# A change to a kernel

A Trainium2 kernel in raw Bass. Each change is traced through the code before it is run; then its result is given, and at the end why.

## The inputs

The reference program's inputs, by name, type and shape:

~~~text
x: float32 [16, 256, 256]
ctx_1024: float32 [16, 256, 256]
L0_attn_Wqkv: float32 [256, 768]
L0_attn_Wproj: float32 [256, 256]
L0_attn_lambda_q1: float32 [128]
L0_attn_lambda_k1: float32 [128]
L0_attn_lambda_q2: float32 [128]
L0_attn_lambda_k2: float32 [128]
L0_xattn_w_q: float32 [256, 256]
L0_xattn_w_k: float32 [256, 256]
L0_xattn_w_v: float32 [256, 256]
L0_xattn_w_o: float32 [256, 256]
L0_xattn_b_o: float32 [256]
L0_ffn_sg_w: float32 [512, 256]
L0_ffn_su_w: float32 [512, 256]
L0_ffn_sd_w: float32 [256, 512]
L0_ffn_router_w: float32 [8, 256]
L0_ffn_routing_bias: float32 [8]
L0_ffn_wg: float32 [8, 512, 256]
L0_ffn_wu: float32 [8, 512, 256]
L0_ffn_wd: float32 [8, 256, 512]
L1_attn_in_proj_w: float32 [1288, 256]
L1_attn_conv_w: float32 [768, 1, 4]
L1_attn_conv_b: float32 [768]
L1_attn_norm_w: float32 [512]
L1_attn_out_proj_w: float32 [256, 512]
L1_attn_dt_bias: float32 [8]
L1_attn_A_log: float32 [8]
L1_attn_D_param: float32 [8]
L1_xattn_Wq: float32 [256, 256]
L1_xattn_bq: float32 [256]
L1_xattn_Wk: float32 [256, 256]
L1_xattn_bk: float32 [256]
L1_xattn_Wv: float32 [256, 256]
L1_xattn_bv: float32 [256]
L1_xattn_Wo: float32 [256, 256]
L1_xattn_bo: float32 [256]
L1_ffn_wi_w: float32 [1024, 256]
L1_ffn_wo_w: float32 [256, 1024]
L1_ffn_lora_As: float32 [8, 16, 256]
L1_ffn_lora_Bs: float32 [8, 1024, 16]
L1_ffn_top_k_indices: int32 [2]
L1_ffn_top_k_values: float32 [2]
~~~

## The kernel

This version passes the check below. Parts that the changes do not touch are left out, as marked.

~~~python
import math
from contextlib import ExitStack
import numpy as np
import concourse.bass as bass
import concourse.mybir as mybir
from concourse.alu_op_type import AluOpType as ALU
ACT = mybir.ActivationFunctionType
AX = mybir.AxisListType
F32 = mybir.dt.float32
F32R = mybir.dt.float32r
BF16 = mybir.dt.bfloat16
I32 = mybir.dt.int32
# ... lines 13 to 15 left out
S = 256
D = 256
QT = S // P
KT = D // P
HD = 16
# ... lines 21 to 30 left out
    def parity(self, d=0):
        return (self.c + d) % 2
    def has(self, d):
        return not isinstance(self.j, int) or 0 <= self.at(d) < self.count
    def done(self, d=0):
        if isinstance(self.j, int):
            return min(max(self.at(d) + 1, 0), self.count)
        return self.at(d) + 1
def batches(eng, body, first, last, peel_head, peel_tail, count=B):
# ... lines 40 to 81 left out
class RowNorm:
# ... lines 83 to 107 left out
    def residual(self, dve, st, d, banks, row_scale=None):
        n, p = st.done(d), st.parity(d)
        dve.wait_ge(self.y_done, n)
        dve.wait_ge(self.res_loaded[p], (st.nth(d) + 1) * 16)
        if st.has(d - 1):
            dve.wait_ge(self.out_ready, st.done(d - 1))
        for q in range(QT):
            if row_scale is None:
                last = dve.tensor_tensor(self.r[:, q, :], banks[q], self.x_res[p][:, q, :], ALU.add)
            else:
# ... lines 118 to 123 stand in the diff
        dve.wait_ge(self.stat_ready, 2 * n)
        dve.memset(self.gate[:], 0.0)
        for q in range(QT):
            dve.bn_aggr(self.mv[:, q, :], self.stats[:, q, :]).then_inc(self.mean_ready, 1)
        dve.wait_ge(self.mean_ready, 2 * n)
        dve.tensor_scalar(self.var_eps[:], self.mv[:, :, 1], EPS, None, ALU.add).then_inc(self.eps_ready, 1)
    def constants(self, pool):
# ... lines 131 to 135 left out
    def finish(self, dve, st, d):
# ... lines 137 to 140 left out
        for q in range(QT):
            last = dve.tensor_scalar(self.y_out[p][:, q, :], self.r[:, q, :], self.mv[:, q, 0:1],
                                     self.rstd[:, q:q + 1], ALU.subtract, ALU.mult)
        last.then_inc(self.out_ready, 1)
def cross_attention(nc, stage, x_in, x_out, ctx_t, weights, biases, bias_cols, consts, causal):
    H, PAIRS = 16, 8
    TERMS = 3 * HD
# ... lines 148 to 151 left out
    with ExitStack() as stack:
# ... lines 153 to 198 left out
        qk_dram = [nc.dram_tensor(f"{stage}_qk{i}", (2, TERMS, H * S), F32, kind="Internal").ap()
# ... lines 200 to 208 left out
        xT_done, xhi_ready, xlo_ready = m.sem("xT_done"), m.sem("xhi_ready"), m.sem("xlo_ready")
# ... lines 210 to 235 left out
        def _(sp):
# ... lines 237 to 248 left out
            def load_stack(st, tile):
# ... lines 250 to 252 left out
                for ab in range(2):
                    h0 = 8 * tile + 4 * ab
                    sp.dma_start(stacks[p][ab * HALF:ab * HALF + TERMS, :, 4 * tile:4 * tile + 4, :].bitcast(F32),
# ... lines 256 to 292 left out
        def _(pe):
# ... lines 294 to 306 left out
            def project(w, hi, lo, done):
                for f in range(KT):
                    for k in range(KT):
                        cols = slice(f * P, (f + 1) * P)
# ... lines 311 to 314 left out
            def rows_product(w, hi, lo, done):
                for q in range(QT):
                    for k in range(KT):
                        cols = slice(q * P, (q + 1) * P)
# ... lines 319 to 321 left out
            def project_q(st):
                pe.wait_ge(xhi_ready, st.done(3))
                pe.wait_ge(xlo_ready, st.done(3))
# ... lines 325 to 354 left out
            def max_scores(st, i):
# ... lines 356 to 365 left out
                for q in range(QT):
                    keys = P if causal and q == 0 else S
                    for ab in range(2):
                        at = slice(ab * HALF, ab * HALF + TERMS)
# ... lines 370 to 378 left out
            def scores(st, i):
# ... lines 380 to 385 left out
                for j, k in enumerate((1, 0)):
                    first_q = P if causal and k == 1 else 0
                    for ab in range(2):
                        at = slice(ab * HALF, ab * HALF + TERMS + 1)
# ... lines 390 to 393 left out
            def weighted(st, d, g):
# ... lines 395 to 400 left out
                for part in range(4):
                    k = part % 2
                    first_q = P if causal and k == 1 else 0
                    cols = slice((1 - k) * S + first_q, (2 - k) * S)
                    for quad in range(4):
                        rows = slice(32 * quad, 32 * quad + 32)
# ... lines 407 to 443 left out
        def _(act):
            act.wait_ge(consts_loaded, CONSTS * 16)
            def keep(full, done, kept, lo_ready, st, col):
# ... lines 447 to 449 left out
                if has_qkv_bias:
                    for f in range(KT):
                        last = nc.scalar.activation(full[:, f, :], misc[:, f * S:(f + 1) * S],
                                                    ACT.Identity, bias=bqk[:, col + f:col + f + 1])
                else:
                    last = nc.scalar.activation(full[:].rearrange("p k s -> p (k s)"), misc[:], ACT.Identity)
                last.then_inc(kept, 1)
            def round_high(full, split, kept, hi_ready, saved, st):
# ... lines 458 to 460 left out
                nc.scalar.activation(split[:, 0], full[:], ACT.Identity).then_inc(hi_ready, 1)
            def keep_max(st, d, tile):
# ... lines 463 to 465 left out
                nc.scalar.activation(max_row[:, tile, :], max_ps[1][0:H, 0, 0:P], ACT.Identity
                                     ).then_inc(maxT_kept, 1)
            def load_row(st, d, tile):
                p = st.parity(d)
                act.wait_ge(maxT_kept, st.at(d) * 2 + tile + 1)
                for ab in range(2):
                    at = ab * HALF + TERMS
# ... lines 473 to 484 left out
            def keep_weighted(st, d, tile):
# ... lines 486 to 488 left out
                nc.scalar.activation(comb[tile][:].rearrange("p a s -> p (a s)"), out_ps[:],
                                     ACT.Identity).then_inc(comb_ready, 1)
# ... lines 491 to 499 left out
            def body(st):
                for i in range(PAIRS):
# ... lines 502 to 515 left out
                    if i == 0 and st.has(1):
# ... lines 517 to 519 left out
                        nc.scalar.activation(v_full[:].rearrange("p q d -> p (q d)"), misc[:],
                                             ACT.Identity).then_inc(v_kept, 1)
# ... lines 522 to 527 left out
                    if st.has(3):
                        if i == 4:
                            keep(k_full, k_done, k_kept, klo_ready, st, 2)
                        if i == 5:
# ... lines 532 to 534 left out
                            nc.scalar.activation(x_hi[:].rearrange("p k s -> p (k s)"), misc[:],
                                                 ACT.Identity).then_inc(xhi_ready, 1)
# ... lines 537 to 540 left out
        def _(dve):
# ... lines 542 to 544 left out
            dve.tensor_tensor(w_lo[:], w_all[:], w_hi[:].bitcast(F32), ALU.subtract).then_inc(w_lo_ready, 1)
# ... lines 546 to 593 left out
            def body(st):
                for i in range(PAIRS):
# ... lines 596 to 599 left out
                    if i == 5 and st.has(3):
                        dve.wait_ge(xhi_ready, st.done(3))
                        dve.tensor_tensor(x_lo[:].rearrange("p k s -> p (k s)"), misc[:],
                                          x_hi[:].bitcast(F32).rearrange("p k s -> p (k s)"),
                                          ALU.subtract).then_inc(xlo_ready, 1)
# ... lines 605 to 612 left out
        def _(pool):
# ... lines 614 to 620 left out
            def split_context(st):
# ... lines 622 to 628 left out
                pool.tensor_tensor(c_lo[p][:], c_t[p][:], c_hi[p][:].bitcast(F32), ALU.subtract).then_inc(clo_ready, 1)
# ... lines 630 to 635 left out
            def part_o(st, d, tile):
# ... lines 637 to 643 left out
                pool.tensor_tensor(o_lo[:, tile, :], o_full[:, tile, :], o_hi[:, tile, :].bitcast(F32),
                                   ALU.subtract).then_inc(olo_ready, 1)
# ... lines 646 to 656 left out
            def split_low(full, split, hi_ready, lo_ready, st):
                pool.wait_ge(hi_ready, st.done(3))
                pool.tensor_tensor(split[:, 1], full[:], split[:, 0].bitcast(F32),
                                   ALU.subtract).then_inc(lo_ready, 1)
# ... lines 661 to 686 left out
def self_attention(nc, stage, x_in, x_out, weights, w_out, lambdas, coef_parts, lambda_init, consts, aside):
    H, PAIRS, TILES, JQ, JK, GROUPS = 32, 16, 4, 32, 8, 8
    TERMS = 3 * HD
# ... lines 690 to 693 left out
    with ExitStack() as stack:
# ... lines 695 to 697 left out
        wo_hi = m.sb("wo_hi", [P, 6, D], F32R)
# ... lines 699 to 762 left out
        xT_done, xhi_ready, xlo_ready = m.sem("xT_done"), m.sem("xhi_ready"), m.sem("xlo_ready")
# ... lines 764 to 854 left out
        def _(pe):
# ... lines 856 to 884 left out
            def project_q(st, part):
                if part == 0:
                    if st.has(-1):
                        pe.wait_ge(r_ready, st.done(-1))
                    pe.wait_ge(xhi_ready, st.done(3))
                    pe.wait_ge(xlo_ready, st.done(3))
# ... lines 891 to 910 left out
            def output_2(st):
                if st.has(3):
                    pe.wait_ge(xlo_ready, st.done(3))
# ... lines 914 to 1010 left out
        def _(act):
# ... lines 1012 to 1025 left out
            def sort_q(st, d, tile):
# ... lines 1027 to 1031 left out
                nc.scalar.activation(q_stack[:, 4 * tile:4 * tile + 4, :].rearrange("r h (i j) -> r (h i) j", j=JQ),
                                     q_raw[p][:, :, 32 * tile:32 * tile + 32].bitcast(F32).rearrange("r j t -> r t j"),
                                     ACT.Identity).then_inc(q_sorted[tile], 1)
# ... lines 1035 to 1041 left out
            def keep_weighted(st, d, tile):
# ... lines 1043 to 1046 left out
                nc.scalar.activation(comb[tile % 2][:].rearrange("p a s -> p (a s)"), out_ps[:],
                                     ACT.Identity).then_inc(comb_ready, 1)
            def keep_q(st, part):
# ... lines 1050 to 1052 left out
                nc.scalar.activation(q_full[:, :, 2 * part:2 * part + 2, :],
                                     misc[:].rearrange("p (k a t) -> p a k t", k=2, a=2),
                                     ACT.Identity).then_inc(q_kept, 1)
            def round_q(st, part):
# ... lines 1057 to 1059 left out
                nc.scalar.activation(q_split[:, 0, :, 2 * part:2 * part + 2, :], q_full[:, :, 2 * part:2 * part + 2, :],
                                     ACT.Identity).then_inc(qhi_ready, 1)
# ... lines 1062 to 1070 left out
            def body(st):
                for i in range(PAIRS):
# ... lines 1073 to 1091 left out
                    if st.has(3):
                        if i == 0:
# ... lines 1094 to 1096 left out
                            nc.scalar.activation(x_hi[:].rearrange("p k s -> p (k s)"), misc[:],
                                                 ACT.Identity).then_inc(xhi_ready, 1)
# ... lines 1099 to 1102 left out
                        if i == 8:
# ... lines 1104 to 1106 left out
                            nc.scalar.activation(k_full[:], misc[:, 0:S], ACT.Identity).then_inc(k_kept, 1)
                        if i == 9:
# ... lines 1109 to 1111 left out
                            nc.scalar.activation(k_split[:, 0, :], k_full[:], ACT.Identity).then_inc(khi_ready, 1)
                        if i == 10:
# ... lines 1114 to 1116 left out
                            nc.scalar.activation(v_tok[:].rearrange("p q c -> p (q c)"), misc[:, 0:S],
                                                 ACT.Identity).then_inc(v_kept, 1)
                    if i == 7 and st.has(-1):
                        finish_rows(st)
                    if i == 14 and st.has(0):
# ... lines 1122 to 1124 left out
                        nc.scalar.activation(y_hi[:].rearrange("p q d -> p (q d)"), misc[:],
                                             ACT.Identity).then_inc(yhi_ready, 1)
            run(act, body)
        @block.vector
        def _(dve):
# ... lines 1130 to 1137 left out
            dve.tensor_tensor(w_lo[:], w_all, w_hi[:].bitcast(F32), ALU.subtract).then_inc(w_lo_ready, 1)
            dve.wait_ge(lam_exp_ready, 1)
            dve.tensor_tensor(lam[:, 0:1], lam_exp[:, 0:1], lam_exp[:, 1:2], ALU.subtract).then_inc(lam_step, 1)
# ... lines 1141 to 1149 left out
            dve.tensor_copy(wo_hi[:], wo_all).then_inc(w_hi_ready, 1)
            dve.wait_ge(w_hi_ready, 2)
            dve.tensor_tensor(wo_lo[:], wo_all, wo_hi[:].bitcast(F32), ALU.subtract).then_inc(w_lo_ready, 1)
# ... lines 1153 to 1193 left out
            def body(st):
                for i in range(PAIRS):
                    if st.has(1):
                        take_max(st, i)
                    if i == 1 and st.has(3):
                        dve.wait_ge(xhi_ready, st.done(3))
                        dve.tensor_tensor(x_lo[:].rearrange("p k s -> p (k s)"), misc[:],
                                          x_hi[:].bitcast(F32).rearrange("p k s -> p (k s)"),
                                          ALU.subtract).then_inc(xlo_ready, 1)
# ... lines 1203 to 1208 left out
                    if i == 15 and st.has(0):
                        dve.wait_ge(yhi_ready, st.done(0))
                        dve.tensor_tensor(y_lo[:].rearrange("p q d -> p (q d)"), misc[:],
                                          y_hi[:].bitcast(F32).rearrange("p q d -> p (q d)"),
                                          ALU.subtract).then_inc(ylo_ready, 1)
# ... lines 1214 to 1217 left out
        def _(pool):
# ... lines 1219 to 1230 left out
            def part_o(st, d, tile):
# ... lines 1232 to 1238 left out
                pool.tensor_tensor(o_lo[:, tile, :], o_full[:, b, :], o_hi[:, tile, :].bitcast(F32),
                                   ALU.subtract).then_inc(olo_ready, 1)
# ... lines 1241 to 1265 left out
            def split_q(st, part):
                pool.wait_ge(qhi_ready, 2 * st.done(3) - 1 + part)
                at = slice(2 * part, 2 * part + 2)
                pool.tensor_tensor(q_split[:, 1, :, at, :], q_full[:, :, at, :], q_split[:, 0, :, at, :].bitcast(F32),
                                   ALU.subtract).then_inc(qlo_ready, 1)
            def body(st):
                for i in range(PAIRS):
# ... lines 1273 to 1288 left out
                    if i == 11 and st.has(3):
                        pool.wait_ge(khi_ready, st.done(3))
                        pool.tensor_tensor(k_split[:, 1, :], k_full[:], k_split[:, 0, :].bitcast(F32),
                                           ALU.subtract).then_inc(klo_ready, 1)
# ... lines 1293 to 1312 left out
def expert_tiles(nc, stage, x_in, x_tiles, y_tiles, slot, weight, router, router_bias, experts_in, experts_out,
# ... lines 1314 to 1316 left out
    PAIRS = WT // 2
# ... lines 1318 to 1320 left out
    with ExitStack() as stack:
# ... lines 1322 to 1327 left out
        before, ones = table[:, 0:P], table[:, P:2 * P]
# ... lines 1329 to 1336 left out
        hit, key, rest, both, mine, place = (full(n) for n in ("hit", "key", "rest", "both", "mine", "place"))
# ... lines 1338 to 1367 left out
        u_ps = [m.ps(f"u_ps{i}") for i in range(PAIRS)]
        y_ps = [m.ps(f"y_ps{i}") for i in range(2)]
# ... lines 1370 to 1385 left out
        xT_done, xhi_ready, xlo_ready = m.sem("xT_done"), m.sem("xhi_ready"), m.sem("xlo_ready")
# ... lines 1387 to 1393 left out
        def shared(st, d=0):
            return isinstance(st.j, int) and st.at(d) < SHARED
        def sets(st, d=0):
            n = st.at(d) - SHARED + 2
            return min(max(n, 1), ROUTED + 1) if isinstance(st.j, int) else n
        def turn(st, d=0):
            return st.nth(d) - SHARED // 2 + 1
        def buffer(st, d=0):
            return 0 if shared(st, d) else 1 - st.parity(d)
        def fresh(st, d=0):
# ... lines 1404 to 1435 left out
        def _(pe):
# ... lines 1437 to 1464 left out
            def transpose_x(st):
# ... lines 1466 to 1471 left out
                if st.has(0):
                    pe.wait_ge(xlo_ready, st.done(0))
# ... lines 1474 to 1478 left out
            def expand(st, f):
                p, w, n = st.parity(0), buffer(st), st.at(0) * PAIRS + f
                if f == 0:
                    pe.wait_ge(xhi_ready, st.done(0))
                    pe.wait_ge(xlo_ready, st.done(0))
# ... lines 1484 to 1524 left out
        def _(act):
            for b in range(SCANS):
# ... lines 1527 to 1529 left out
                nc.scalar.activation(scan[b % 2][:].rearrange("p k s -> p (k s)"), g_ps[b % 2][:],
                                     ACT.Identity).then_inc(scan_kept, 1)
                if b == 7:
                    act.wait_ge(raw_loaded, 32)
                    nc.scalar.activation(in_hi[0][:], in_raw[0][:], ACT.Identity).then_inc(inhi_ready, 1)
                if b == 11:
                    nc.scalar.activation(out_hi[0][:], out_raw[0][:], ACT.Identity).then_inc(outhi_ready, 1)
# ... lines 1537 to 1543 left out
            def split_in(st):
# ... lines 1545 to 1547 left out
                nc.scalar.activation(in_hi[p][:], in_raw[p][:], ACT.Identity).then_inc(inhi_ready, 1)
            def split_out(st):
# ... lines 1550 to 1552 left out
                nc.scalar.activation(out_hi[p][:], out_raw[p][:], ACT.Identity).then_inc(outhi_ready, 1)
            def body(st):
                p = st.parity(0)
                for f in range(PAIRS):
                    if f == 0 and fresh(st, 1):
                        split_in(st)
                    if f == 1 and st.has(1):
# ... lines 1560 to 1562 left out
                        nc.scalar.activation(x_hi[1 - p][:].rearrange("p k s -> p (k s)"), xT_ps[:],
                                             ACT.Identity).then_inc(xhi_ready, 1)
# ... lines 1565 to 1568 left out
                    if st.has(0):
# ... lines 1570 to 1577 left out
                        nc.scalar.activation(h_hi[p][f][:].rearrange("p j s -> p (j s)"), h[f][:],
                                             ACT.Identity).then_inc(hhi_ready, 1)
            run(act, body)
        @block.vector
        def _(dve):
# ... lines 1583 to 1662 left out
            def lower_in(p, n):
                dve.wait_ge(inhi_ready, n)
                dve.tensor_tensor(in_lo[p][:], in_raw[p][:], in_hi[p][:].bitcast(F32),
                                  ALU.subtract).then_inc(inlo_ready, 1)
            def lower_out(p, n):
                dve.wait_ge(outhi_ready, n)
                dve.tensor_tensor(out_lo[p][:], out_raw[p][:], out_hi[p][:].bitcast(F32),
                                  ALU.subtract).then_inc(outlo_ready, 1)
# ... lines 1671 to 1689 left out
            def body(st):
# ... lines 1691 to 1693 left out
                for f in range(PAIRS):
                    if f == 1 and st.has(1):
                        dve.wait_ge(xhi_ready, st.done(1))
                        if st.has(-1):
                            dve.wait_ge(gu_done, 2 * PAIRS * st.done(-1))
                        dve.tensor_tensor(x_lo[1 - p][:].rearrange("p k s -> p (k s)"), xT_ps[:],
                                          x_hi[1 - p][:].bitcast(F32).rearrange("p k s -> p (k s)"),
                                          ALU.subtract).then_inc(xlo_ready, 1)
                        if not st.has(0):
                            score_experts()
                    if st.has(0):
# ... lines 1705 to 1710 left out
                        dve.tensor_tensor(h[f][:], u_ps[f][:], silu[f][:], ALU.mult).then_inc(h_ready, 1)
# ... lines 1712 to 1728 left out
        def _(pool):
# ... lines 1730 to 1777 left out
            def body(st):
# ... lines 1779 to 1781 left out
                for f in range(PAIRS):
                    if st.has(0):
                        n = st.at(0) * PAIRS + f
                        pool.wait_ge(hhi_ready, n + 1)
                        pool.tensor_tensor(h_lo[p][f][:].rearrange("p j s -> p (j s)"), h[f][:],
                                           h_hi[p][f][:].bitcast(F32).rearrange("p j s -> p (j s)"),
                                           ALU.subtract).then_inc(hlo_ready, 1)
# ... lines 1789 to 1791 left out
def state_space(nc, stage, y_tiles, slot, weight, routed_loaded, x_out, w_in, conv_w, conv_b, norm_w, w_out, dt_bias,
                a_log, d_cols, tri, consts):
    N_IN, NH, HP, FT = 1288, 8, 64, 4
    INNER = FT * P
    DT0 = N_IN - NH
    PAIRS = B // 2
# ... lines 1798 to 1802 left out
    with ExitStack() as stack:
        m = Memory(nc, stack, stage)
        w_hi, w_lo = m.sb("w_hi", [P, KT, N_IN], F32R), m.sb("w_lo", [P, KT, N_IN], F32R)
        wo_hi, wo_lo = m.sb("wo_hi", [P, FT, D], F32R), m.sb("wo_lo", [P, FT, D], F32R)
# ... lines 1807 to 1814 left out
        after, one_r = m.sb("after", [P, P], F32R), m.sb("one_r", [P, P], F32R)
# ... lines 1816 to 1842 left out
        wo_in = xs[:].rearrange("p i f s -> p (i f s)")[:, 0:FT * D].rearrange("p (f d) -> p f d", d=D)
# ... lines 1844 to 1846 left out
        y_ps = [m.ps(f"y_ps{i}") for i in range(2)]
# ... lines 1848 to 1853 left out
        xT_done, xhi_ready, xlo_ready = m.sem("xT_done"), m.sem("xhi_ready"), m.sem("xlo_ready")
# ... lines 1855 to 1903 left out
        def _(pe):
# ... lines 1905 to 1907 left out
            def transpose_x(b):
                pe.wait_ge(x_ready, b + 1)
                if b:
                    pe.wait_ge(xlo_ready, b)
# ... lines 1912 to 1928 left out
            def project(n, i):
# ... lines 1930 to 1933 left out
                if name == UNITS[0]:
                    pe.wait_ge(xhi_ready, 2 * jp + 2)
                    pe.wait_ge(xlo_ready, 2 * jp + 2)
# ... lines 1937 to 2011 left out
            def output(b):
                pe.wait_ge(yhi_ready, b + 1)
                pe.wait_ge(ylo_ready, 2 * b + 2)
                pe.wait_ge(xlo_ready, min(b + 5, B))
# ... lines 2016 to 2077 left out
        def _(act):
# ... lines 2079 to 2146 left out
            def split_x(b):
# ... lines 2148 to 2150 left out
                nc.scalar.activation(cols_of(x_hi[b // 2 % 2], b), xT_ps[:].rearrange("p (k s) -> p k s", s=S),
                                     ACT.Identity).then_inc(xhi_ready, 1)
            def split_y(n):
# ... lines 2154 to 2158 left out
                nc.scalar.activation(y_hi[:].rearrange("p f s -> p (f s)"), flat, ACT.Identity).then_inc(yhi_ready, 1)
# ... lines 2160 to 2227 left out
        def _(dve):
# ... lines 2229 to 2236 left out
            dve.tensor_copy(wo_hi[:], wo_in).then_inc(wo_ready, 1)
# ... lines 2238 to 2244 left out
            def moments(b, r, stats, mv, var, low, stats_there, mean_there, eps_there):
                for q in range(QT):
                    dve.bn_stats(stats[:, q, :], r[:, q, :]).then_inc(stats_there, 1)
                dve.wait_ge(stats_there, 2 * b + 2)
                dve.memset(gate[:], 0.0)
                for q in range(QT):
                    dve.bn_aggr(mv[:, q, :], stats[:, q, :]).then_inc(mean_there, 1)
                dve.wait_ge(mean_there, 2 * b + 2)
                dve.tensor_scalar(low[:], mv[:, :, 0], -1.0, None, ALU.mult)
                dve.tensor_scalar(var[:], mv[:, :, 1], EPS, None, ALU.add).then_inc(eps_there, 1)
# ... lines 2255 to 2297 left out
            def exponent_terms(n):
# ... lines 2299 to 2313 left out
                dve.tensor_tensor(a_lo[:], a[:], a_hi[:].bitcast(F32), ALU.subtract).then_inc(alo_ready, 1)
# ... lines 2315 to 2347 left out
            def residual(b):
                i, p = b % 8, b % 2
                dve.wait_ge(y_done, b + 1)
                dve.wait_ge(scale_ready, b + 1)
                if b >= 2:
                    dve.wait_ge(stored[p], b // 2 * 16)
                for q in range(QT):
                    last = dve.scalar_tensor_tensor(y_out[p][:, q, :], xT_ps[:, q * D:(q + 1) * D],
                                                    row_scale[:, q:q + 1], x[i][:, q, :], ALU.mult, ALU.add)
                last.then_inc(r_ready, 1)
            def row_moments(b):
# ... lines 2359 to 2362 left out
                moments(b, y_out[p], stats, mv[p], var[p], low[p], stat_ready, mean_ready, eps_ready)
            def skip_terms(n, blk):
# ... lines 2365 to 2369 left out
                for i in range(2):
                    f = 2 * blk + i
                    last = dve.scalar_tensor_tensor(yz[:, f, :], cols_of(xs[:, n // 2 % 2, f, :], n), dcol[:, f:f + 1],
                                                    y_ps[blk][:, i * S:(i + 1) * S], ALU.mult, ALU.add)
                last.then_inc(yd_ready, 1)
            def lower_x(b):
                dve.wait_ge(xhi_ready, b + 1)
                dve.tensor_tensor(cols_of(x_lo[b // 2 % 2], b), xT_ps[:].rearrange("p (k s) -> p k s", s=S),
                                  cols_of(x_hi[b // 2 % 2], b).bitcast(F32), ALU.subtract).then_inc(xlo_ready, 1)
# ... lines 2379 to 2382 left out
            for n in STEPS:
# ... lines 2384 to 2386 left out
                if n % 2 == 0:
# ... lines 2388 to 2402 left out
                    if late:
                        residual(n - 1)
# ... lines 2405 to 2413 left out
                else:
# ... lines 2415 to 2428 left out
                    if late:
                        residual(n - 1)
# ... lines 2431 to 2444 left out
        def _(pool):
# ... lines 2446 to 2483 left out
            def split_y(n, half):
# ... lines 2485 to 2488 left out
                f = slice(2 * half, 2 * half + 2)
                pool.tensor_tensor(y_lo[:, f, :], yz[:, f, :], y_hi[:, f, :].bitcast(F32),
                                   ALU.subtract).then_inc(ylo_ready, 1)
            def split_weights():
                pool.wait_ge(ready, 1)
                pool.tensor_tensor(w_lo[:], w_all, w_hi[:].bitcast(F32), ALU.subtract).then_inc(lo_ready, 1)
                pool.wait_ge(wo_ready, 2)
                pool.tensor_tensor(wo_lo[:], wo_in, wo_hi[:].bitcast(F32), ALU.subtract).then_inc(lo_ready, 1)
# ... lines 2497 to 2537 left out
def lora_feed_forward(nc, stage, x_in, x_out, wi, wo, lora_a, lora_b, top_idx, top_val, expert_of_row, rank_of_row,
                      consts):
    F, FT, RANK = 1024, 8, 16
    PAIRS = FT // 2
    SPAN = 2 * RANK
    TERMS = 3 * SPAN
    BLOCKS = 2 * KT
    with ExitStack() as stack:
        m = Memory(nc, stack, stage)
        w_in = m.sb("w_in", [P, KT, F])
        wo_in = m.sb("wo_in", [P, FT, D])
        a_in, b_in = m.sb("a_in", [P, D]), m.sb("b_in", [P, F])
# ... lines 2550 to 2552 left out
        wo_hi, wo_lo = m.sb("wo_hi", [P, FT, D], F32R), m.sb("wo_lo", [P, FT, D], F32R)
# ... lines 2554 to 2557 left out
        a_hi, a_lo = m.sb("a_hi", [P, KT, TERMS], F32R), m.sb("a_lo", [P, KT, TERMS], F32R)
        b_terms = m.sb("b_terms", [TERMS, F], F32R)
# ... lines 2560 to 2563 left out
        u_terms = [m.sb(f"u_terms{i}", [TERMS, S], F32R) for i in range(2)]
        z0 = [m.sb(f"z0_{i}", [P, 2 * S]) for i in range(2)]
        z1 = [m.sb(f"z1_{i}", [P, 2 * S]) for i in range(2)]
        g_full = [m.sb(f"g_full{i}", [P, 2 * S]) for i in range(2)]
        g_hi = [m.sb(f"g_hi{i}", [P, 2, S], F32R) for i in range(PAIRS)]
# ... lines 2569 to 2571 left out
        u_ps = m.ps("u_ps")
        y_ps = [m.ps(f"y_ps{q}", (P, 512)) for q in range(QT)]
        lora_loaded, w_loaded, wo_loaded = m.sem("lora_loaded"), m.sem("w_loaded"), m.sem("wo_loaded")
# ... lines 2575 to 2578 left out
        wohi_ready, wolo_ready = m.sem("wohi_ready"), m.sem("wolo_ready")
        a_done, ahi_ready, alo_ready = m.sem("a_done"), m.sem("ahi_ready"), m.sem("alo_ready")
        b_done, bhi_ready, blo_ready = m.sem("b_done"), m.sem("bhi_ready"), m.sem("blo_ready")
        x_loaded = m.sems("x_loaded")
        xT_done, xhi_ready, xlo_ready = m.sem("xT_done"), m.sem("xhi_ready"), m.sem("xlo_ready")
        u_done, uhi_ready, ulo_ready = m.sem("u_done"), m.sem("uhi_ready"), m.sem("ulo_ready")
        z_done, z0_ready, delta_done = m.sem("z_done"), m.sem("z0_ready"), m.sem("delta_done")
        z1_ready, g_ready = m.sem("z1_ready"), m.sem("g_ready")
        ghi_ready, glo_ready, out_done, y_done = (m.sem("ghi_ready"), m.sem("glo_ready"),
                                                  m.sem("out_done"), m.sem("y_done"))
        norm = RowNorm(m, x_in, x_out, y_done)
# ... lines 2590 to 2592 left out
        def block_of(n):
            return n // 2, slice(n % 2 * 512, n % 2 * 512 + 512)
        @block.sync
        def _(sp):
            sp.dma_start(a_in[:], lora_a).then_inc(lora_loaded, 16)
            sp.dma_start(b_in[:], lora_b).then_inc(lora_loaded, 16)
# ... lines 2599 to 2604 left out
            sp.dma_start(wo_in[:], wo).then_inc(wo_loaded, 16)
            sp.dma_start(val[:], top_val.partition_broadcast(P)).then_inc(val_loaded, 16)
            def body(st):
# ... lines 2608 to 2611 left out
                if st.has(-1):
                    norm.load(sp, st, -1)
                    norm.store(sp, st, -1)
            run(sp, body)
            norm.all_stored(sp)
        @block.tensor
        def _(pe):
            pe.wait_ge(lora_loaded, 5 * 16)
            pe.wait_ge(first_ready, 1)
            for n in range(BLOCKS):
                d, cols = block_of(n)
                pe.matmul(z_ps[n][:], a_in[:, d * P:(d + 1) * P], b_first[:, cols],
                          start=True, stop=True).then_inc(lora_done, 1)
            pe.wait_ge(pick_ready, 4)
            rows, signed = (t[:].rearrange("p t k r -> p (t k r)") for t in pick)
            for d in range(KT):
# ... lines 2628 to 2636 stand in the diff
                    pe.wait_ge(ident_loaded, 16)
                pe.wait_ge(x_loaded[p], (st.nth(1) + 1) * 16)
                if st.has(0):
                    pe.wait_ge(xlo_ready, st.done(0))
                for k in range(KT):
                    for q in range(QT):
# ... lines 2643 to 2657 stand in the diff
                last.then_inc(u_done, 1)
            def expand(st, f):
                p, n = st.parity(0), st.at(0) * PAIRS + f
                if f == 0:
                    if not st.has(-1):
                        pe.wait_ge(wmlo_ready, BLOCKS)
                    pe.wait_ge(xhi_ready, st.done(0))
                    pe.wait_ge(xlo_ready, st.done(0))
                if st.has(-1):
                    pe.wait_ge(z1_ready, n - 3)
                for j in range(2):
                    cols = slice((2 * f + j) * P, (2 * f + j + 1) * P)
# ... lines 2670 to 2675 left out
            def add_delta(st, f):
                p, n = st.parity(0), st.at(0) * PAIRS + f
                pe.wait_ge(z0_ready, n + 1)
                if f == 0:
                    if not st.has(-1):
                        pe.wait_ge(blo_ready, 1)
                    pe.wait_ge(ulo_ready, st.done(0))
                for j in range(2):
                    cols = slice((2 * f + j) * P, (2 * f + j + 1) * P)
                    last = pe.matmul(z_ps[f][:, j * S:(j + 1) * S], b_terms[:, cols], u_terms[p][:],
                                     start=False, stop=True, skip_group_check=True)
                last.then_inc(delta_done, 1)
            def contract(st, d, f):
                n = st.at(d) * PAIRS + f
                if f == 0 and not st.has(d - 1):
                    pe.wait_ge(wolo_ready, 1)
                    pe.wait_ge(blo_ready, 1)
                pe.wait_ge(ghi_ready, n + 1)
                pe.wait_ge(glo_ready, n + 1)
                if f == 0 and st.has(d - 1):
                    pe.wait_ge(norm.r_ready, st.done(d - 1))
                for q in range(QT):
                    cols = slice(q * P, (q + 1) * P)
                    for j in range(2):
                        last = product3(pe, y_ps[q][:, 0:D], (g_hi[f][:, j, cols], g_lo[f][:, j, cols]),
                                        (wo_hi[:, 2 * f + j, :], wo_lo[:, 2 * f + j, :]),
                                        f == 0 and j == 0, f == PAIRS - 1 and j == 1)
                last.then_inc(y_done if f == PAIRS - 1 else out_done, 1)
            def body(st):
                for f in range(PAIRS):
                    if st.has(0):
# ... lines 2707 to 2714 stand in the diff
                        contract(st, 0, f - 2)
                    if st.has(0):
                        add_delta(st, f)
            run(pe, body)
        def g_free(eng, st, f):
            if st.has(-1):
                eng.wait_ge(*((y_done, st.done(-1)) if f == PAIRS - 1
                              else (out_done, st.at(0) * (PAIRS - 1) - (PAIRS - 2) + f)))
        @block.scalar
        def _(act):
            for n in range(BLOCKS):
                d, cols = block_of(n)
                act.wait_ge(merged_ready, n + 1)
                nc.scalar.activation(wm_hi[:, d, cols], merged[:, d, cols], ACT.Identity).then_inc(wmhi_ready, 1)
# ... lines 2729 to 2740 stand in the diff
                        n = st.at(0) * PAIRS + f
                        act.wait_ge(z_done, n + 1)
# ... lines 2743 to 2759 stand in the diff
                        if st.has(-1):
# ... lines 2761 to 2766 stand in the diff
            dve.wait_ge(lora_loaded, 5 * 16)
            for k in range(2):
                dve.tensor_tensor(sel[:, k:k + 1], row_expert[:], idx[:, k:k + 1],
                                  ALU.is_equal).then_inc(sel_ready, 1)
            dve.wait_ge(sel_ready, 2)
            dve.tensor_scalar(b_first[:], b_in[:], sel[:, 0:1], None, ALU.mult).then_inc(first_ready, 1)
            for which, k, sign in ((0, 0, 1.0), (0, 1, 1.0), (1, 0, -1.0), (1, 1, 1.0)):
# ... lines 2774 to 2780 left out
            def low(n):
                d, cols = block_of(n)
                dve.wait_ge(wmhi_ready, n + 1)
                dve.tensor_tensor(wm_lo[:, d, cols], merged[:, d, cols], wm_hi[:, d, cols].bitcast(F32),
                                  ALU.subtract).then_inc(wmlo_ready, 1)
            for n in range(BLOCKS):
                merge(n)
                if n:
                    low(n - 1)
            low(BLOCKS - 1)
# ... lines 2791 to 2804 stand in the diff
                        p = st.parity(1)
                        dve.wait_ge(xhi_ready, st.done(1))
                        if st.has(-1):
                            dve.wait_ge(z_done, st.done(-1) * PAIRS)
# ... lines 2809 to 2821 stand in the diff
                        dve.wait_ge(z1_ready, n + 1)
                        if f >= 2 or st.has(-1):
                            dve.wait_ge(ghi_ready, n - 1)
                            dve.wait_ge(glo_ready, n - 1)
# ... lines 2826 to 2832 stand in the diff
        @block.gpsimd
        def _(pool):
            norm.constants(pool)
            pool.wait_ge(wohi_ready, 1)
            pool.tensor_tensor(wo_lo[:], wo_in[:], wo_hi[:].bitcast(F32), ALU.subtract).then_inc(wolo_ready, 1)
            def body(st):
                for f in range(PAIRS):
                    if st.has(0):
                        n = st.at(0) * PAIRS + f
                        pool.wait_ge(ghi_ready, n + 1)
                        g_free(pool, st, f)
                        pool.tensor_tensor(g_lo[f][:].rearrange("p j s -> p (j s)"), g_full[f % 2][:],
                                           g_hi[f][:].bitcast(F32).rearrange("p j s -> p (j s)"),
                                           ALU.subtract).then_inc(glo_ready, 1)
                    if f == 1 and st.has(-1):
                        norm.inverse_root(pool, st, -1)
# ... lines 2849 to 2949 left out
~~~

## The check

Each version is built for the chip and then run in the instruction-level simulator with its race detector on. The run must end, and the outputs must be finite and agree with the reference within bounds. A version can fail by a data race, a semaphore race, a deadlock, NaN or inf, wrong values, a read of memory that it has not written, or a refusal by the build. The simulator fills memory that was never written with NaN and refuses most reads of bytes that still belong to an earlier tile.

## Change 1, to the kernel above

~~~diff
--- before.py
+++ after.py
@@ -118,6 +118,8 @@
                 last = dve.scalar_tensor_tensor(self.r[:, q, :], banks[q], row_scale[:, q:q + 1],
                                                 self.x_res[p][:, q, :], ALU.mult, ALU.add)
         last.then_inc(self.r_ready, 1)
+    def moments(self, dve, st, d):
+        n = st.done(d)
         dve.wait_ge(self.r_ready, n)
         for q in range(QT):
             dve.bn_stats(self.stats[:, q, :], self.r[:, q, :]).then_inc(self.stat_ready, 1)
@@ -2628,9 +2630,10 @@
                 last = pe.matmul(u_ps[:, d * TERMS:(d + 1) * TERMS], a_in[:, d * P:(d + 1) * P], rows,
                                  start=True, stop=True)
             last.then_inc(a_done, 1)
-            for f in range(2):
-                last = pe.matmul(y_ps[f][0:TERMS, :], signed, b_in[:, f * 512:(f + 1) * 512], start=True, stop=True)
-            last.then_inc(b_done, 1)
+            def terms_of_b():
+                for f in range(2):
+                    last = pe.matmul(y_ps[f][0:TERMS, :], signed, b_in[:, f * 512:(f + 1) * 512], start=True, stop=True)
+                last.then_inc(b_done, 1)
             def transpose_x(st):
                 p = st.parity(1)
                 if not st.has(0):
@@ -2643,15 +2646,15 @@
                         last = pe.transpose(xT_ps[:, k * S + q * P:k * S + (q + 1) * P],
                                             x_tok[p][:, q, k * P:(k + 1) * P], ident[:])
                 last.then_inc(xT_done, 1)
-            def project_u(st):
-                p = st.parity(1)
-                if st.has(0):
-                    pe.wait_ge(ulo_ready, st.done(0))
+            def project_u(st, d):
+                p = st.parity(d)
+                if st.has(d - 1):
+                    pe.wait_ge(ulo_ready, st.done(d - 1))
                 else:
                     pe.wait_ge(ahi_ready, 1)
                     pe.wait_ge(alo_ready, 1)
-                pe.wait_ge(xhi_ready, st.done(1))
-                pe.wait_ge(xlo_ready, st.done(1))
+                pe.wait_ge(xhi_ready, st.done(d))
+                pe.wait_ge(xlo_ready, st.done(d))
                 for k in range(KT):
                     last = product3(pe, u_ps[0:TERMS, 0:S], (a_hi[:, k, :], a_lo[:, k, :]),
                                     (x_hi[p][:, k, :], x_lo[p][:, k, :]), k == 0, k == KT - 1)
@@ -2707,8 +2710,12 @@
                         expand(st, f)
                     if f == 1 and st.has(1):
                         transpose_x(st)
-                    if f == 3 and st.has(1):
-                        project_u(st)
+                        if not st.has(0):
+                            terms_of_b()
+                    if f == 3 and st.has(1) and st.has(0):
+                        project_u(st, 1)
+                    if f == 0 and st.has(0) and not st.has(-1):
+                        project_u(st, 0)
                     if f < 2 and st.has(-1):
                         contract(st, -1, f + 2)
                     if f >= 2 and st.has(0):
@@ -2729,12 +2736,16 @@
             act.wait_ge(a_done, 1)
             nc.scalar.activation(a_hi[:].rearrange("p k t -> p (k t)"), u_ps[:, 0:KT * TERMS],
                                  ACT.Identity).then_inc(ahi_ready, 1)
-            act.wait_ge(b_done, 1)
-            for f in range(2):
-                last = nc.scalar.activation(b_terms[:, f * 512:(f + 1) * 512], y_ps[f][0:TERMS, :], ACT.Identity)
-            last.then_inc(bhi_ready, 1)
-            act.wait_ge(wo_loaded, 16)
-            nc.scalar.activation(wo_hi[:], wo_in[:], ACT.Identity).then_inc(wohi_ready, 1)
+            def upper_b():
+                act.wait_ge(b_done, 1)
+                for f in range(2):
+                    last = nc.scalar.activation(b_terms[:, f * 512:(f + 1) * 512], y_ps[f][0:TERMS, :], ACT.Identity)
+                last.then_inc(bhi_ready, 1)
+            def upper_u(st, d):
+                act.wait_ge(u_done, st.done(d))
+                if st.has(d - 2):
+                    act.wait_ge(delta_done, st.done(d - 2) * PAIRS)
+                nc.scalar.activation(u_terms[st.parity(d)][:], u_ps[0:TERMS, 0:S], ACT.Identity).then_inc(uhi_ready, 1)
             def body(st):
                 for f in range(PAIRS):
                     if st.has(0):
@@ -2743,17 +2754,10 @@
                         if f >= 2 or st.has(-1):
                             act.wait_ge(g_ready, n - 1)
                         nc.scalar.activation(z0[f % 2][:], z_ps[f][:], ACT.Relu).then_inc(z0_ready, 1)
-                    if f == 3 and st.has(1):
-                        act.wait_ge(u_done, st.done(1))
-                        if st.has(-1):
-                            act.wait_ge(delta_done, st.done(-1) * PAIRS)
-                        nc.scalar.activation(u_terms[st.parity(1)][:], u_ps[0:TERMS, 0:S], ACT.Identity
-                                             ).then_inc(uhi_ready, 1)
-                    if st.has(0):
-                        act.wait_ge(g_ready, n + 1)
-                        g_free(act, st, f)
-                        nc.scalar.activation(g_hi[f][:].rearrange("p j s -> p (j s)"), g_full[f % 2][:],
-                                             ACT.Identity).then_inc(ghi_ready, 1)
+                    if f == 3 and st.has(1) and st.has(0):
+                        upper_u(st, 1)
+                    if f == 0 and st.has(0) and not st.has(-1):
+                        upper_u(st, 0)
                     if f == 1 and st.has(1):
                         p = st.parity(1)
                         act.wait_ge(xT_done, st.done(1))
@@ -2761,6 +2765,15 @@
                             act.wait_ge(z_done, st.done(-1) * PAIRS)
                         nc.scalar.activation(x_hi[p][:].rearrange("p k s -> p (k s)"), xT_ps[:],
                                              ACT.Identity).then_inc(xhi_ready, 1)
+                    if st.has(0):
+                        act.wait_ge(g_ready, n + 1)
+                        g_free(act, st, f)
+                        nc.scalar.activation(g_hi[f][:].rearrange("p j s -> p (j s)"), g_full[f % 2][:],
+                                             ACT.Identity).then_inc(ghi_ready, 1)
+                    if f == 1 and not st.has(0):
+                        upper_b()
+                        act.wait_ge(wo_loaded, 16)
+                        nc.scalar.activation(wo_hi[:], wo_in[:], ACT.Identity).then_inc(wohi_ready, 1)
             run(act, body)
         @block.vector
         def _(dve):
@@ -2791,14 +2804,20 @@
             dve.wait_ge(ahi_ready, 1)
             dve.tensor_tensor(a_lo[:].rearrange("p k t -> p (k t)"), u_ps[:, 0:KT * TERMS],
                               a_hi[:].bitcast(F32).rearrange("p k t -> p (k t)"), ALU.subtract).then_inc(alo_ready, 1)
-            dve.wait_ge(bhi_ready, 1)
-            third = slice(2 * SPAN, TERMS)
-            for f in range(2):
-                cols = slice(f * 512, (f + 1) * 512)
-                last = dve.tensor_tensor(b_terms[third, cols], y_ps[f][third, :], b_terms[third, cols].bitcast(F32),
-                                         ALU.subtract)
-            last.then_inc(blo_ready, 1)
             dve.wait_ge(val_loaded, 16)
+            def lower_b():
+                dve.wait_ge(bhi_ready, 1)
+                third = slice(2 * SPAN, TERMS)
+                for f in range(2):
+                    cols = slice(f * 512, (f + 1) * 512)
+                    last = dve.tensor_tensor(b_terms[third, cols], y_ps[f][third, :],
+                                             b_terms[third, cols].bitcast(F32), ALU.subtract)
+                last.then_inc(blo_ready, 1)
+            def lower_u(st, d):
+                p, second = st.parity(d), slice(SPAN, 2 * SPAN)
+                dve.wait_ge(uhi_ready, st.done(d))
+                dve.tensor_tensor(u_terms[p][second, :], u_ps[second, 0:S], u_terms[p][second, :].bitcast(F32),
+                                  ALU.subtract).then_inc(ulo_ready, 1)
             def body(st):
                 for f in range(PAIRS):
                     if f == 2 and st.has(1):
@@ -2809,13 +2828,16 @@
                         dve.tensor_tensor(x_lo[p][:].rearrange("p k s -> p (k s)"), xT_ps[:],
                                           x_hi[p][:].bitcast(F32).rearrange("p k s -> p (k s)"),
                                           ALU.subtract).then_inc(xlo_ready, 1)
-                    if f == 3 and st.has(1):
-                        p, second = st.parity(1), slice(SPAN, 2 * SPAN)
-                        dve.wait_ge(uhi_ready, st.done(1))
-                        dve.tensor_tensor(u_terms[p][second, :], u_ps[second, 0:S], u_terms[p][second, :].bitcast(F32),
-                                          ALU.subtract).then_inc(ulo_ready, 1)
+                        if not st.has(0):
+                            lower_b()
+                    if f == 3 and st.has(1) and st.has(0):
+                        lower_u(st, 1)
+                    if f == 0 and st.has(0) and not st.has(-1):
+                        lower_u(st, 0)
                     if st.has(0):
                         n = st.at(0) * PAIRS + f
+                        if f == 1 and st.has(-1):
+                            norm.residual(dve, st, -1, [y[:, 0:D] for y in y_ps])
                         dve.wait_ge(delta_done, n + 1)
                         dve.tensor_scalar(z1[f % 2][:], z_ps[f][:], 0.0, val[:, 1:2],
                                           ALU.max, ALU.mult).then_inc(z1_ready, 1)
@@ -2826,7 +2848,9 @@
                         dve.scalar_tensor_tensor(g_full[f % 2][:], z0[f % 2][:], val[:, 0:1], z1[f % 2][:],
                                                  ALU.mult, ALU.add).then_inc(g_ready, 1)
                     if f == 1 and st.has(-1):
-                        norm.residual(dve, st, -1, [y[:, 0:D] for y in y_ps])
+                        if not st.has(0):
+                            norm.residual(dve, st, -1, [y[:, 0:D] for y in y_ps])
+                        norm.moments(dve, st, -1)
                     if f == 3 and st.has(-1):
                         norm.finish(dve, st, -1)
             run(dve, body)
~~~

### Trace

1. Hunks in order.
- RowNorm: `residual` ends at `last.then_inc(self.r_ready, 1)`. The stats, gate, mean and eps part becomes `moments(dve, st, d)` with its own `n`.
- PE setup: the y_ps matmuls over `signed` and `b_in` become `terms_of_b()`.
- PE: `project_u` takes d.
- PE body: `terms_of_b` runs after the first transpose. `project_u(st, 0)` runs at f == 0 of batch 0, and `project_u(st, 1)` at f == 3 only when has(0).
- ACT: `upper_b` and `upper_u` are defined. x_hi moves ahead of g_hi, and upper_b and wo_hi move to the prologue trip.
- DVE: `lower_b` and `lower_u` are defined. `residual` at f == 1 goes ahead of z1, and `moments` follows g.
No buffer, bank or semaphore is added.

2. Does another caller of `residual` lose its statistics? The printed callers of `norm.residual` are both in lora_feed_forward, and each path there reaches `norm.moments`. state_space has its own `residual(b)` and `row_moments`. Many lines of cross_attention and self_attention are left out, so a call there cannot be excluded. No printed line outside lora_feed_forward builds a RowNorm. Such a call would leave eps_ready short, but nothing printed shows one.

3. Trip at(0) = -1: has(1) true, has(0) and has(-1) false.
- PE f=1: transpose_x gives xT_done 1, then `terms_of_b` gives b_done 1.
- ACT f=1: x_hi waits xT_done 1 and gives xhi 1. The moved g_hi block is skipped, so the unset `n` is not read. `upper_b` waits b_done 1 and gives bhi 1. wo_hi follows after wo_loaded 16, giving wohi 1.
- DVE f=2: waits xhi 1, gives xlo 1, then `lower_b` waits bhi 1 and gives blo 1.
- Pool is held before its body by `pool.wait_ge(wohi_ready, 1)`, and ACT reaches that increment without needing Pool.
The chain has no cycle. ahi and alo were produced before the bodies.

4. Names in the closures: `signed` is assigned before PE's body runs. `last` and `f` inside `terms_of_b`, `upper_b` and `lower_b` are local, and `third` is local to `lower_b`. Nothing else printed reads `third`. The operands are unchanged: b_terms partitions 64 to 96 against y_ps partitions 64 to 96.

5. Trip at(0) = 0, f=0.
- PE: expand waits wmlo BLOCKS, xhi 1, xlo 1; z_done 1. `project_u(st, 0)`: has(-1) is false, so it waits ahi and alo, then xhi 1 and xlo 1, and reads x_hi[parity 0]. u_done 1. Then add_delta waits z0 1, blo 1, ulo 1.
- ACT: z0 waits z_done 1. `upper_u(st, 0)` waits u_done 1; has(-2) is false; uhi 1. Then g_hi waits g_ready 1.
- DVE: `lower_u` waits uhi 1, gives ulo 1, then waits delta_done 1.
PE add_delta follows from z0 1 and ulo 1, so delta_done 1, z1 and g_ready 1 come in turn. ACT gets past its wait. The f=0 order is live.

6. Is u_ps still being read when project_u(0) writes it? Its readers were a_hi on ACT and a_lo on DVE, and `pe.wait_ge(ahi_ready, 1)` with `alo_ready` covers both. At f=3 of the same trip project_u(st, 1) waits ulo 1, which follows uhi 1. Both readers are again finished.

7. y_ps held the b terms until lower_b. Its first overwrite is contract(st, 0, 0) at f=2, where has(-1) is false, so wolo 1 and `pe.wait_ge(blo_ready, 1)` are taken. blo follows bhi through DVE, so ACT's read is covered too. b_terms is read first on PE by add_delta after blo 1.

8. Is x_hi[0] overwritten while the later project_u(0) still reads it? The next write to that parity is batch 2, in trip at(0) = 1, after z_done done(-1)*4 = 4. z_done 4 comes from expand f=3 of batch 0, issued behind project_u(0) at f=0. The Trainium skill's TensorE page says matmuls start and complete in program order, so the read is done. x_lo has the same wait on DVE.

9. u_terms: upper_u(st, 1) in trip 0 writes slot 1, its first use. In trip 1 it writes slot 0 after delta_done 4. In trip 0 the counts are done(0) = 1 for batch 0 and done(1) = 2 for batch 1, and uhi and ulo each increment in that order on one engine, uhi on ACT and ulo on DVE.

10. Does early `residual` make a cycle? Take middle trip a = 5, f=1. DVE has finished z1 and g of n=20 and waits y_done 5. PE at f=1: expand(n=21) waits z1_ready 18, already met. transpose_x waits xlo_ready 6, met in the previous trip, and x_loaded. contract(-1, 3) waits ghi and glo 20, whose g was made by DVE in trip 4. Neither needs DVE's f=1 work. To get to f=1 PE passes add_delta(20), which needs z0 21 and ulo 6; ulo 6 was made at f=3 of trip 4. ACT's g_hi for n=19 precedes its trip 5, and Pool follows it. y_done 5 arrives.
res_loaded comes from SP, whose previous norm.store needs the `out_ready` of finish at f=3 of trip 4. Lines 2608 to 2611 of SP are left out; the shift is inside one f step, ahead of work that x_loaded does not visibly need.

11. r_ready and moments: residual increments once per batch, either under has(0) or under `if not st.has(0)`, never both. In the drain trip at(0) = B, the second branch runs it, then moments. contract(st, 0, 0) at f=2 waits r_ready 5 before rewriting y_ps. moments waits r_ready n before bn_stats, stat_ready 2n, mean_ready 2n. The earlier readers of mv and rstd in finish are covered by residual's wait on `self.out_ready` for d-1.

12. Pool at f=1 does g_lo, then inverse_root. g_lo needs g_hi(21), which needs g_ready 22 from DVE, issued between residual and moments. DVE then gives eps without waiting for Pool; finish at f=3 waits for the root. No loop forms.

13. ACT x_hi ahead of g_hi at f=1: it waits xT_done done(1) and z_done done(-1)*4. PE's transpose precedes contract and add_delta(21), so g_hi(21) is not among its causes. DVE at f=1 needs only z0(21), already issued before x_hi. DVE f=2 waits xhi 7, given by then. g_full slot reuse still waits ghi and glo n-1.

14. In loop trips has() is always true, so the special cases vanish and `project_u(st, 1)` keeps its place. The head must be peeled through at(0) = 0, which the unchanged `if not st.has(-1)` waits in expand also need; the batches code is left out.

15. Weighing: no fault follows from the printed lines. The riskiest new access is project_u(st, 0) writing u_ps and reading x_hi[0] late; it closes with `pe.wait_ge(alo_ready, 1)` and the z_done wait before batch 2's x_hi. The remaining doubt is an unseen caller of RowNorm.residual, which would hang. The forecast is a pass.

Verdict before the run: it passes the check (chance of passing: 88 in 100).

### Result

The version failed with a data race.

~~~text
PsumBankConflict: PSUM bank conflict (core 0): Activation READ(ffn_y_ps0) and the earlier PE WRITE(ffn_y_ps0) both use PSUM bank 6, partitions 0-31, and nothing orders them: the earlier instruction is PE instruction #20204 and engine Activation is only synchronized with PE instructions through #20198.
Prior Instruction I-28686 :  PE Matmult out=[dt.float32@ffn_y_ps0_set:[[512, 128], [1, 256]]] in=[dt.float32r@ffn_wo_hi_set+1280:[[2048, 128], [1, 256]], dt.float32r@ffn_g_lo2_set+256:[[512, 128], [1, 128]]] start_tensor_calc=False stop_tensor_calc=False tile_size=(128, 128) tile_position=(0, 0) 
Current Instruction I-29008 : ACT Activation wait:S[ffn_b_done]>=1 out=[dt.float32r@ffn_b_terms_set:[[1024, 96], [1, 512]]] in=[dt.float32@ffn_y_ps0_set:[[512, 96], [1, 512]], 0, 1, 0] func=ActivationFunctionType.Identity 
~~~

## Trying a fix

The message sets an ACT read of `ffn_y_ps0` behind `ffn_b_done`>=1 against a PE write. That write uses `ffn_g_lo2` and `wo_hi` offset 1280 = 5 * 256, so 2 * f + j = 5: contract with f = 2, j = 1, not `terms_of_b`. The read is `upper_b` run a second time. The added `if f == 1 and not st.has(0):` holds at at(0) = -1, but also in the drain trip at(0) = B. There b_done is long 1, so nothing holds ACT back from `contract(st, -1, 2)`. PE and DVE call their halves under `st.has(1)`, false in the drain; ACT's guard lacks it. The repair must limit the block, the repeated `wo_hi` write included, to the prologue; another wait would leave a stray second split.

~~~diff
--- before.py
+++ after.py
@@ -2771,5 +2771,5 @@
                         nc.scalar.activation(g_hi[f][:].rearrange("p j s -> p (j s)"), g_full[f % 2][:],
                                              ACT.Identity).then_inc(ghi_ready, 1)
-                    if f == 1 and not st.has(0):
+                    if f == 1 and st.has(1) and not st.has(0):
                         upper_b()
                         act.wait_ge(wo_loaded, 16)
~~~

With `st.has(1)` in the guard, `upper_b` and the `wo_hi` copy run only at at(0) = -1, where PE and DVE run their halves. bhi_ready and wohi_ready each end at 1, the counts waited for, and the drain keeps only contract, residual, moments and finish. No buffer, wait or semaphore is added. A second fault late in the drain could still show, but residual's y_done wait and moments' r_ready wait order that work. Chance of passing: 94 in 100.

The patched version passed the check.

The run confirms the repaired guard under the check; the patched version was not run on a chip. The patch cures the fault: the second pass no longer exists, no order is added, and nothing of the change is given up. No run tested the repeated `wo_hi` write by itself. That the trips go from at(0) = -1 to B rests on the left-out lines of `batches` and `run`; the message itself shows the read behind a contract write. The forecast's "the drain keeps only contract, residual, moments and finish" is too narrow: Pool's `norm.inverse_root(pool, st, -1)` and SP's `norm.load(sp, st, -1)` and `norm.store(sp, st, -1)` run there too.

## Why change 1 failed

The Trainium skill's PSUM page gives the rule: two engines on one bank and quadrant must be ordered. Before the change the reads stood ahead of `def body(st)` and ran once, and `pe.wait_ge(blo_ready, 1)` held the first contract behind them. That wait covers one pass only. The repeated wo_hi write is likely a second race with the contract matmuls (not run by itself).

On a chip the PSUM page gives PSUM_COLLISION and possibly wrong read data if the accesses overlap. The b_terms so spoiled have no later printed reader, but the run can end with error 1004.

The trace in hindsight. Step 3 ran `if f == 1 and not st.has(0):` only for at(0) = -1, and step 1 had described that block as moved "to the prologue trip", taking the intention for the condition. Step 11 did enter the drain trip at(0) = B, but only for DVE's residual and moments; ACT was never run there.

Step 7 closed y_ps with "ACT's read is covered too", which is true of the first read only. Step 14 said the special cases vanish in loop trips and did not ask whether they return in the tail.

The printed `0 <= self.at(d) < self.count` shows has(0) false at both ends. Step 15's claim that no fault follows from the printed lines was false, and its remaining doubt, an unseen caller, was not the cause. Step 13's "DVE at f=1 needs only z0(21)" leaves out `dve.wait_ge(delta_done, n + 1)` and residual's y_done wait; this had no part in the fault.

To carry over. When one-time setup moves into a pipelined body behind `not st.has(0)`, evaluate the guard on the drain trip as well as the prologue, for each engine separately. A wait on a count reached in the setup gives no order the second time.
